# Two-layer autoencoder: summed encoder matmul with ReLU, then decoder matmul

A Trainium2 kernel in raw Bass, and a series of changes to it. Each change is traced through the code, then its result is given.

The kernel streams 128-row weight chunks through an eight-slot ring `w_raw`, 64 chunks for the encoder (four passes of 16) and 64 for the decoder (two passes of 32). ScalarE copies each chunk and its activation slice into float32r `w_hi` and `v_hi`, VectorE subtracts to get `w_lo` and `v_lo`, and TensorE adds hi·hi, hi·lo and lo·hi into eight PSUM banks. The split buffers have four slots. At the end of each pass ScalarE drains the banks with bias, through ReLU into `f_sb` for the encoder and into `out_sb` for the decoder. Hand-written semaphores (`w_loaded`, `x_loaded`, `bias_loaded`, `hi_done`, `lo_done`, `tile_multiplied`, `bank_drained`, `stored`) count DMAs, chunks and banks and order the engines.

## The reference

~~~python
import numpy as np
import jax
import jax.numpy as jnp
def _softmax(x, axis=-1):
    return jax.nn.softmax(x, axis=axis)
def _gelu(x):
    return jax.nn.gelu(x, approximate=True)
def _silu(x):
    return jax.nn.silu(x)
def _sigmoid(x):
    return jax.nn.sigmoid(x)
def _layernorm(x, axis=-1, eps=1e-05):
    m = jnp.mean(x, axis=axis, keepdims=True)
    v = jnp.var(x, axis=axis, keepdims=True)
    return (x - m) / jnp.sqrt(v + eps)
def _scatter_add(tgt, idx, src, axis=0):
    return tgt.at[idx].add(src)
def _segment_sum(src, seg, n):
    return jax.ops.segment_sum(src, seg, n)
kernel_name = 'mk_rec_standalone_d1_rec_r8_7edb0b'
def setup_inputs(seed: int=0):
    np.random.seed(seed)
    _w = jnp.asarray
    def _rec_inputs():
        import jax
        import jax.numpy as jnp
        _rk = jax.random.key(seed)
        r_x = -0.000520686 + 1.00062 * jax.random.normal(jax.random.fold_in(_rk, 1), (512, 2, 1024), jnp.float32)
        return r_x
    r_x = _rec_inputs()
    def _L0_rec_setup():
        import jax, jax.numpy as jnp
        import numpy as np
        B, L, D, F = (1024, 2, 1024, 4096)
        key = jax.random.key(seed)
        k1, k2, k3 = jax.random.split(key, 3)
        scale = 1.0 / np.sqrt(D)
        x = jax.random.normal(k1, (B, L, D), dtype=jnp.float32)
        W_enc = jax.random.normal(k2, (L, D, F), dtype=jnp.float32) * scale
        b_enc = jnp.zeros((F,), dtype=jnp.float32)
        W_dec = jax.random.normal(k3, (L, F, D), dtype=jnp.float32) * scale
        b_dec = jnp.zeros((L, D), dtype=jnp.float32)
        return {'x': x, 'W_enc': W_enc, 'b_enc': b_enc, 'W_dec': W_dec, 'b_dec': b_dec}
    _L0_rec_all = _L0_rec_setup()
    _L0_rec_in = {k: v for k, v in _L0_rec_all.items() if k in ('W_enc', 'b_enc', 'W_dec', 'b_dec')}
    del _L0_rec_all
    return {'r_x': r_x, 'L0_rec_W_enc': _L0_rec_in['W_enc'], 'L0_rec_b_enc': _L0_rec_in['b_enc'], 'L0_rec_W_dec': _L0_rec_in['W_dec'], 'L0_rec_b_dec': _L0_rec_in['b_dec']}
def reference(r_x, L0_rec_W_enc, L0_rec_b_enc, L0_rec_W_dec, L0_rec_b_dec):
    import jax
    import jax.numpy as jnp
    def _L0_rec_ref(x, W_enc, b_enc, W_dec, b_dec):
        import jax, jax.numpy as jnp
        import numpy as np
        B, L, D, F = (1024, 2, 1024, 4096)
        f = jax.nn.relu(jnp.einsum('bld,ldf->bf', x, W_enc) + b_enc)
        x_hat = jnp.einsum('bf,lfd->bld', f, W_dec) + b_dec
        return x_hat
    y = _L0_rec_ref(r_x, L0_rec_W_enc, L0_rec_b_enc, L0_rec_W_dec, L0_rec_b_dec)
    return y
_drawn_inputs = setup_inputs
def setup_inputs(seed=0):
    import zlib
    import numpy as np
    out = dict(_drawn_inputs(seed))
    spreads = {'L0_rec_b_enc': (0.0, 0.1), 'L0_rec_b_dec': (0.0, 0.1)}
    factors = {}
    for name, (base, spread) in spreads.items():
        noise = np.random.default_rng([zlib.crc32(name.encode()), seed]).standard_normal(out[name].shape)
        drawn = base * np.exp(spread * noise) if base else spread * noise
        out[name] = jnp.asarray(drawn.astype(out[name].dtype))
    for name, factor in factors.items():
        out[name] = (out[name] * factor).astype(out[name].dtype)
    return out
~~~

## The kernel

This version passes the check below.

~~~python
from contextlib import ExitStack
import concourse.bass as bass
from concourse import mybir
def autoencoder_kernel(nc, xT, w_enc, b_enc, w_dec, b_dec, outT):
    F32 = mybir.dt.float32
    F32R = mybir.dt.float32r
    ACT = mybir.ActivationFunctionType
    ALU = mybir.AluOpType
    P = 128
    K, B = xT.shape
    LAYERS, F, D = w_dec.shape
    BANKS = 8
    W = BANKS * P
    ENC_K, DEC_K = K // P, F // P
    ENC_PASSES, DEC_PASSES = F // W, LAYERS * D // W
    assert D == W and B == 512
    ENC_CHUNKS = ENC_PASSES * ENC_K
    SPLIT = 4
    RAW = 8
    AHEAD = SPLIT - 1
    assert ENC_K % RAW == 0 and DEC_K % RAW == 0 and RAW % SPLIT == 0
    ENC_ROUNDS, DEC_ROUNDS = ENC_K // RAW, DEC_K // RAW
    DEC_FIRST = ENC_PASSES * ENC_ROUNDS
    w_enc = w_enc.rearrange("l d f -> (l d) f")
    with ExitStack() as ctx:
        def sbuf(name, shape, dt=F32):
            return ctx.enter_context(nc.sbuf_tensor(name, shape, dt))
        def sem(name):
            return ctx.enter_context(nc.semaphore(name))
        x_sb = sbuf("x_sb", [P, ENC_K, B])
        f_sb = sbuf("f_sb", [P, DEC_K, B])
        w_raw = sbuf("w_raw", [P, RAW, W])
        w_hi = sbuf("w_hi", [P, SPLIT, W], F32R)
        w_lo = sbuf("w_lo", [P, SPLIT, W], F32R)
        v_hi = sbuf("v_hi", [P, SPLIT, B], F32R)
        v_lo = sbuf("v_lo", [P, SPLIT, B], F32R)
        out_sb = sbuf("out_sb", [P, BANKS, B])
        b_enc_sb = sbuf("b_enc_sb", [P, DEC_K])
        b_dec_sb = sbuf("b_dec_sb", [P, DEC_PASSES * BANKS])
        sums = ctx.enter_context(nc.psum_tensor("sums", [P, BANKS, B], F32))
        w_loaded = [sem(f"w_loaded{s}") for s in range(RAW)]
        x_loaded = [sem(f"x_loaded{j}") for j in range(ENC_K)]
        bias_loaded = sem("bias_loaded")
        hi_done = sem("hi_done")
        lo_done = sem("lo_done")
        tile_multiplied = sem("tile_multiplied")
        bank_drained = sem("bank_drained")
        stored = [sem(f"stored{m}") for m in range(BANKS)]
        block = ctx.enter_context(nc.Block())
        @block.sync
        def _(sp):
            def load_w(src, rounds, j):
                if type(rounds) is not int or rounds * RAW + j >= RAW:
                    sp.wait_ge(lo_done, rounds * RAW + (j - RAW + 1))
                sp.dma_start(w_raw[:, j % RAW, :], src).then_inc(w_loaded[j % RAW], 16)
            def store(h):
                for m in range(BANKS):
                    sp.wait_ge(bank_drained, (ENC_PASSES + h) * BANKS + m + 1)
                    row = (h * BANKS + m) * P
                    sp.dma_start(outT[row:row + P, :], out_sb[:, m, :]).then_inc(stored[m], 16)
            for j in range(ENC_K):
                sp.dma_start(x_sb[:, j, :], xT[j * P:(j + 1) * P, :]).then_inc(x_loaded[j], 16)
                load_w(w_enc[j * P:(j + 1) * P, 0:W], 0, j)
            sp.dma_start(b_enc_sb[:], b_enc).then_inc(bias_loaded, 16)
            sp.dma_start(b_dec_sb[:], b_dec).then_inc(bias_loaded, 16)
            with sp.Fori(1, ENC_PASSES) as g:
                for j in range(ENC_K):
                    load_w(w_enc[j * P:(j + 1) * P, bass.ds(g * W, W)], g * ENC_ROUNDS, j)
            for h in range(DEC_PASSES):
                first = DEC_FIRST + h * DEC_ROUNDS
                for j in range(RAW):
                    load_w(w_dec[h, j * P:(j + 1) * P, :], first, j)
                if h > 0:
                    store(h - 1)
                with sp.Fori(1, DEC_ROUNDS) as r:
                    for j in range(RAW):
                        load_w(w_dec[h, bass.ds(r * (RAW * P) + j * P, P), :], r + first, j)
            store(DEC_PASSES - 1)
            for m in range(BANKS):
                sp.wait_ge(stored[m], DEC_PASSES * 16)
        @block.scalar
        def _(act):
            def hi(v, rounds, j):
                act.wait_ge(w_loaded[j % RAW], (rounds + (j // RAW + 1)) * 16)
                if type(rounds) is not int or rounds * RAW + j >= SPLIT:
                    act.wait_ge(tile_multiplied, rounds * (RAW * BANKS) + (j + 1 - SPLIT) * BANKS)
                nc.scalar.copy(v_hi[:, j % SPLIT, :], v)
                nc.scalar.copy(w_hi[:, j % SPLIT, :], w_raw[:, j % RAW, :]).then_inc(hi_done, 1)
            def hi_x(rounds, j):
                act.wait_ge(x_loaded[j], 16)
                hi(x_sb[:, j, :], rounds, j)
            def drain_encoder(g, rounds):
                act.wait_ge(bias_loaded, 32)
                for m in range(BANKS):
                    act.wait_ge(tile_multiplied, rounds * (RAW * BANKS) + (m + 1 - BANKS))
                    tile = g * BANKS + m
                    nc.scalar.activation(f_sb[:, bass.ds(tile, 1), :], sums[:, m:m + 1, :], ACT.Relu,
                                         bias=b_enc_sb[:, bass.ds(tile, 1)]).then_inc(bank_drained, 1)
            def drain_decoder(h):
                rounds = DEC_FIRST + (h + 1) * DEC_ROUNDS
                for m in range(BANKS):
                    act.wait_ge(tile_multiplied, rounds * (RAW * BANKS) + (m + 1 - BANKS))
                    if h > 0:
                        act.wait_ge(stored[m], h * 16)
                    tile = h * BANKS + m
                    nc.scalar.activation(out_sb[:, m, :], sums[:, m, :], ACT.Identity,
                                         bias=b_dec_sb[:, tile:tile + 1]).then_inc(bank_drained, 1)
            for j in range(AHEAD):
                hi_x(0, j)
            with act.Fori(0, ENC_PASSES - 1) as g:
                for j in range(AHEAD, ENC_K):
                    hi_x(g * ENC_ROUNDS, j)
                for j in range(AHEAD):
                    hi_x((g + 1) * ENC_ROUNDS, j)
                drain_encoder(g, (g + 1) * ENC_ROUNDS)
            for j in range(AHEAD, ENC_K):
                hi_x((ENC_PASSES - 1) * ENC_ROUNDS, j)
            act.wait_ge(bank_drained, (ENC_PASSES - 1) * BANKS)
            for j in range(AHEAD):
                hi(f_sb[:, j, :], DEC_FIRST, j)
            drain_encoder(ENC_PASSES - 1, DEC_FIRST)
            act.wait_ge(bank_drained, ENC_PASSES * BANKS)
            for h in range(DEC_PASSES):
                first = DEC_FIRST + h * DEC_ROUNDS
                for j in range(AHEAD, RAW):
                    hi(f_sb[:, j, :], first, j)
                with act.Fori(1, DEC_ROUNDS) as r:
                    for j in range(RAW):
                        hi(f_sb[:, bass.ds(r * RAW + j, 1), :], r + first, j)
                if h + 1 < DEC_PASSES:
                    for j in range(AHEAD):
                        hi(f_sb[:, j, :], first + DEC_ROUNDS, j)
                drain_decoder(h)
        @block.vector
        def _(dve):
            def lo(v, rounds, j):
                dve.wait_ge(hi_done, rounds * RAW + (j + 1))
                nc.vector.tensor_tensor(v_lo[:, j % SPLIT, :], v, v_hi[:, j % SPLIT, :].bitcast(F32),
                                        ALU.subtract)
                nc.vector.tensor_tensor(w_lo[:, j % SPLIT, :], w_raw[:, j % RAW, :],
                                        w_hi[:, j % SPLIT, :].bitcast(F32),
                                        ALU.subtract).then_inc(lo_done, 1)
            with dve.Fori(0, ENC_PASSES) as g:
                for j in range(ENC_K):
                    lo(x_sb[:, j, :], g * ENC_ROUNDS, j)
            for h in range(DEC_PASSES):
                first = DEC_FIRST + h * DEC_ROUNDS
                with dve.Fori(0, DEC_ROUNDS) as r:
                    for j in range(RAW):
                        lo(f_sb[:, bass.ds(r * RAW + j, 1), :], r + first, j)
        @block.tensor
        def _(pe):
            def multiply(rounds, j, start=False, stop=False, drained=None):
                pe.wait_ge(hi_done, rounds * RAW + (j + 1))
                pe.wait_ge(lo_done, rounds * RAW + (j + 1))
                s = j % SPLIT
                for m in range(BANKS):
                    if drained is not None:
                        pe.wait_ge(bank_drained, drained + (m + 1))
                    cols = slice(m * P, (m + 1) * P)
                    out = sums[:, m, :]
                    nc.tensor.matmul(out, w_hi[:, s, cols], v_hi[:, s, :], start=start, stop=False)
                    nc.tensor.matmul(out, w_hi[:, s, cols], v_lo[:, s, :], start=False, stop=False)
                    nc.tensor.matmul(out, w_lo[:, s, cols], v_hi[:, s, :], start=False,
                                     stop=stop).then_inc(tile_multiplied, 1)
            multiply(0, 0, start=True)
            with pe.Fori(0, ENC_PASSES) as g:
                for j in range(1, ENC_K):
                    multiply(g * ENC_ROUNDS, j, stop=j == ENC_K - 1)
                multiply((g + 1) * ENC_ROUNDS, 0, start=True, drained=g * BANKS)
            for h in range(DEC_PASSES):
                first = DEC_FIRST + h * DEC_ROUNDS
                if h > 0:
                    multiply(first, 0, start=True, drained=(ENC_PASSES + h - 1) * BANKS)
                for j in range(1, RAW):
                    multiply(first, j)
                with pe.Fori(1, DEC_ROUNDS - 1) as r:
                    for j in range(RAW):
                        multiply(r + first, j)
                for j in range(RAW):
                    multiply(first + DEC_ROUNDS - 1, j, stop=j == RAW - 1)
def kernel(r_x, L0_rec_W_enc, L0_rec_b_enc, L0_rec_W_dec, L0_rec_b_dec):
    import numpy as np
    import concourse.bacc as bacc
    from concourse.bass_utils import run_bass_kernel_spmd
    x, w_enc, b_enc, w_dec, b_dec = (np.asarray(a) for a in (
        r_x, L0_rec_W_enc, L0_rec_b_enc, L0_rec_W_dec, L0_rec_b_dec))
    batch, layers, width = x.shape
    arrays = {
        "xT": np.ascontiguousarray(x.reshape(batch, layers * width).T),
        "w_enc": np.ascontiguousarray(w_enc),
        "b_enc": np.ascontiguousarray(b_enc.reshape(-1, 128).T),
        "w_dec": np.ascontiguousarray(w_dec),
        "b_dec": np.ascontiguousarray(b_dec.reshape(-1, 128).T),
    }
    nc = bacc.Bacc("TRN2", target_bir_lowering=False, num_devices=1)
    args = [nc.dram_tensor(name, a.shape, mybir.dt.from_np(a.dtype), kind="ExternalInput").ap()
            for name, a in arrays.items()]
    out = nc.dram_tensor("outT", (layers * width, batch), mybir.dt.float32, kind="ExternalOutput").ap()
    autoencoder_kernel(nc, *args, out)
    result = run_bass_kernel_spmd(nc, [arrays], core_ids=[0])
    outT = result.results[0]["outT"]
    return np.ascontiguousarray(outT.T).reshape(batch, layers, width)
~~~

## The check

Each version is built for the chip and then run in the instruction-level simulator with its race detector on. The run must end, and the outputs must be finite and agree with the reference within bounds. A version can fail by a data race (a PSUM bank conflict among them), a semaphore race, a deadlock, NaN or inf, wrong values, a read of memory that it has not written, or a refusal by the build. The simulator fills memory that was never written with NaN and refuses most reads of bytes that still belong to an earlier tile.

## Change 1, to the kernel above

~~~diff
--- before.py
+++ after.py
@@ -14,11 +14,13 @@
     ENC_K, DEC_K = K // P, F // P
     ENC_PASSES, DEC_PASSES = F // W, LAYERS * D // W
     assert D == W and B == 512
-    ENC_CHUNKS = ENC_PASSES * ENC_K
     SPLIT = 4
     RAW = 8
     AHEAD = SPLIT - 1
     assert ENC_K % RAW == 0 and DEC_K % RAW == 0 and RAW % SPLIT == 0
+    PIECES = 4
+    PIECE = W // PIECES
+    WARM = 6
     ENC_ROUNDS, DEC_ROUNDS = ENC_K // RAW, DEC_K // RAW
     DEC_FIRST = ENC_PASSES * ENC_ROUNDS
     w_enc = w_enc.rearrange("l d f -> (l d) f")
@@ -35,12 +37,18 @@
         v_hi = sbuf("v_hi", [P, SPLIT, B], F32R)
         v_lo = sbuf("v_lo", [P, SPLIT, B], F32R)
         out_sb = sbuf("out_sb", [P, BANKS, B])
+        zeros = sbuf("zeros", [P, B], mybir.dt.bfloat16)
         b_enc_sb = sbuf("b_enc_sb", [P, DEC_K])
         b_dec_sb = sbuf("b_dec_sb", [P, DEC_PASSES * BANKS])
         sums = ctx.enter_context(nc.psum_tensor("sums", [P, BANKS, B], F32))
         w_loaded = [sem(f"w_loaded{s}") for s in range(RAW)]
         x_loaded = [sem(f"x_loaded{j}") for j in range(ENC_K)]
         bias_loaded = sem("bias_loaded")
+        piece_loaded = [sem(f"piece_loaded{q}") for q in range(PIECES - 1)]
+        hi_begun = sem("hi_begun")
+        hi_helped = sem("hi_helped")
+        lo_begun = sem("lo_begun")
+        zeros_set = sem("zeros_set")
         hi_done = sem("hi_done")
         lo_done = sem("lo_done")
         tile_multiplied = sem("tile_multiplied")
@@ -60,7 +68,13 @@
                     sp.dma_start(outT[row:row + P, :], out_sb[:, m, :]).then_inc(stored[m], 16)
             for j in range(ENC_K):
                 sp.dma_start(x_sb[:, j, :], xT[j * P:(j + 1) * P, :]).then_inc(x_loaded[j], 16)
-                load_w(w_enc[j * P:(j + 1) * P, 0:W], 0, j)
+                if j > 0:
+                    load_w(w_enc[j * P:(j + 1) * P, 0:W], 0, j)
+                else:
+                    for q in range(PIECES):
+                        cols = slice(q * PIECE, (q + 1) * PIECE)
+                        sp.dma_start(w_raw[:, 0, cols], w_enc[0:P, cols]).then_inc(
+                            piece_loaded[q] if q < PIECES - 1 else w_loaded[0], 16)
             sp.dma_start(b_enc_sb[:], b_enc).then_inc(bias_loaded, 16)
             sp.dma_start(b_dec_sb[:], b_dec).then_inc(bias_loaded, 16)
             with sp.Fori(1, ENC_PASSES) as g:
@@ -105,15 +119,23 @@
                     tile = h * BANKS + m
                     nc.scalar.activation(out_sb[:, m, :], sums[:, m, :], ACT.Identity,
                                          bias=b_dec_sb[:, tile:tile + 1]).then_inc(bank_drained, 1)
-            for j in range(AHEAD):
+            act.wait_ge(x_loaded[0], 16)
+            nc.scalar.copy(v_hi[:, 0, 0:B // 2], x_sb[:, 0, 0:B // 2]).then_inc(hi_begun, 1)
+            for q in range(1, PIECES):
+                cols = slice(q * PIECE, (q + 1) * PIECE)
+                act.wait_ge(piece_loaded[q] if q < PIECES - 1 else w_loaded[0], 16)
+                nc.scalar.copy(w_hi[:, 0, cols], w_raw[:, 0, cols]).then_inc(
+                    hi_begun if q < PIECES - 1 else hi_done, 1)
+            for j in range(1, SPLIT):
                 hi_x(0, j)
             with act.Fori(0, ENC_PASSES - 1) as g:
-                for j in range(AHEAD, ENC_K):
+                for j in range(SPLIT, ENC_K):
                     hi_x(g * ENC_ROUNDS, j)
                 for j in range(AHEAD):
                     hi_x((g + 1) * ENC_ROUNDS, j)
                 drain_encoder(g, (g + 1) * ENC_ROUNDS)
-            for j in range(AHEAD, ENC_K):
+                hi_x((g + 1) * ENC_ROUNDS, AHEAD)
+            for j in range(SPLIT, ENC_K):
                 hi_x((ENC_PASSES - 1) * ENC_ROUNDS, j)
             act.wait_ge(bank_drained, (ENC_PASSES - 1) * BANKS)
             for j in range(AHEAD):
@@ -140,7 +162,26 @@
                 nc.vector.tensor_tensor(w_lo[:, j % SPLIT, :], w_raw[:, j % RAW, :],
                                         w_hi[:, j % SPLIT, :].bitcast(F32),
                                         ALU.subtract).then_inc(lo_done, 1)
-            with dve.Fori(0, ENC_PASSES) as g:
+            nc.vector.memset(zeros[:], 0.0).then_inc(zeros_set, 1)
+            dve.wait_ge(piece_loaded[0], 16)
+            nc.vector.tensor_copy(w_hi[:, 0, 0:PIECE], w_raw[:, 0, 0:PIECE]).then_inc(hi_helped, 1)
+            dve.wait_ge(x_loaded[0], 16)
+            nc.vector.tensor_copy(v_hi[:, 0, B // 2:], x_sb[:, 0, B // 2:]).then_inc(hi_helped, 1)
+            dve.wait_ge(hi_begun, 1)
+            dve.wait_ge(hi_helped, 2)
+            nc.vector.tensor_tensor(v_lo[:, 0, :], x_sb[:, 0, :], v_hi[:, 0, :].bitcast(F32),
+                                    ALU.subtract).then_inc(lo_begun, 1)
+            for q in range(PIECES):
+                cols = slice(q * PIECE, (q + 1) * PIECE)
+                if 0 < q < PIECES - 1:
+                    dve.wait_ge(hi_begun, q + 1)
+                elif q == PIECES - 1:
+                    dve.wait_ge(hi_done, 1)
+                nc.vector.tensor_tensor(w_lo[:, 0, cols], w_raw[:, 0, cols], w_hi[:, 0, cols].bitcast(F32),
+                                        ALU.subtract).then_inc(lo_begun if q < PIECES - 1 else lo_done, 1)
+            for j in range(1, ENC_K):
+                lo(x_sb[:, j, :], 0, j)
+            with dve.Fori(1, ENC_PASSES) as g:
                 for j in range(ENC_K):
                     lo(x_sb[:, j, :], g * ENC_ROUNDS, j)
             for h in range(DEC_PASSES):
~~~

Chunk 0's weights arrive as four DMAs, ScalarE and VectorE share its hi split, VectorE makes its lo parts piecewise, and the split of each encoder pass's chunk `AHEAD` moves ahead of that pass's loop over chunks, at the same place in ScalarE's order of chunks. Two things are to be checked: whether `hi_done` still rises once per chunk in the order `lo` and `multiply` count, and whether `hi_begun` and `hi_helped` order every write of `v_hi` and `w_hi` slot 0 before VectorE reads it.

`hi_done` is raised by chunk 0's piece loop and by `hi`. The piece loop runs q = 1, 2, 3; q = 1 and 2 raise `hi_begun`, and only q = 3 raises `hi_done`, to 1. `hi_x(0, j)` for j = 1, 2, 3 makes it 4. Each of the three `act.Fori` trips then splits chunks 4 to 15 of pass g, 0 to 2 of pass g + 1 and, after `drain_encoder`, chunk 3: 16 increments. The closing loop adds 12. The sum 4 + 48 + 12 = 64 is in chunk order and equals `DEC_FIRST * RAW`, where the decoder's counts begin.

`v_hi` slot 0 is written in halves: ScalarE's takes `hi_begun` to 1, and VectorE's second copy takes `hi_helped` to 2. VectorE waits for both counts before `v_lo`. Piece 0 of `w_hi` is VectorE's first counted copy, so `hi_helped` at 2 covers it. Pieces 1 and 2 finish at `hi_begun` 2 and 3 and are read after `dve.wait_ge(hi_begun, q + 1)`; piece 3 is read after `hi_done` at 1. TensorE waits for `lo_done` at 1, behind all of these.

Verdict: it passes the check.

Result: the version passed the check.

## Change 2, on top of change 1

~~~diff
--- before.py
+++ after.py
@@ -14,13 +14,14 @@
     ENC_K, DEC_K = K // P, F // P
     ENC_PASSES, DEC_PASSES = F // W, LAYERS * D // W
     assert D == W and B == 512
+    ENC_CHUNKS = ENC_PASSES * ENC_K
     SPLIT = 4
     RAW = 8
     AHEAD = SPLIT - 1
     assert ENC_K % RAW == 0 and DEC_K % RAW == 0 and RAW % SPLIT == 0
     PIECES = 4
     PIECE = W // PIECES
-    WARM = 6
+    WARM = 8
     ENC_ROUNDS, DEC_ROUNDS = ENC_K // RAW, DEC_K // RAW
     DEC_FIRST = ENC_PASSES * ENC_ROUNDS
     w_enc = w_enc.rearrange("l d f -> (l d) f")
@@ -46,7 +47,6 @@
         bias_loaded = sem("bias_loaded")
         piece_loaded = [sem(f"piece_loaded{q}") for q in range(PIECES - 1)]
         hi_begun = sem("hi_begun")
-        hi_helped = sem("hi_helped")
         lo_begun = sem("lo_begun")
         zeros_set = sem("zeros_set")
         hi_done = sem("hi_done")
@@ -120,8 +120,8 @@
                     nc.scalar.activation(out_sb[:, m, :], sums[:, m, :], ACT.Identity,
                                          bias=b_dec_sb[:, tile:tile + 1]).then_inc(bank_drained, 1)
             act.wait_ge(x_loaded[0], 16)
-            nc.scalar.copy(v_hi[:, 0, 0:B // 2], x_sb[:, 0, 0:B // 2]).then_inc(hi_begun, 1)
-            for q in range(1, PIECES):
+            nc.scalar.copy(v_hi[:, 0, :], x_sb[:, 0, :]).then_inc(hi_begun, 1)
+            for q in range(PIECES):
                 cols = slice(q * PIECE, (q + 1) * PIECE)
                 act.wait_ge(piece_loaded[q] if q < PIECES - 1 else w_loaded[0], 16)
                 nc.scalar.copy(w_hi[:, 0, cols], w_raw[:, 0, cols]).then_inc(
@@ -163,19 +163,14 @@
                                         w_hi[:, j % SPLIT, :].bitcast(F32),
                                         ALU.subtract).then_inc(lo_done, 1)
             nc.vector.memset(zeros[:], 0.0).then_inc(zeros_set, 1)
-            dve.wait_ge(piece_loaded[0], 16)
-            nc.vector.tensor_copy(w_hi[:, 0, 0:PIECE], w_raw[:, 0, 0:PIECE]).then_inc(hi_helped, 1)
-            dve.wait_ge(x_loaded[0], 16)
-            nc.vector.tensor_copy(v_hi[:, 0, B // 2:], x_sb[:, 0, B // 2:]).then_inc(hi_helped, 1)
             dve.wait_ge(hi_begun, 1)
-            dve.wait_ge(hi_helped, 2)
             nc.vector.tensor_tensor(v_lo[:, 0, :], x_sb[:, 0, :], v_hi[:, 0, :].bitcast(F32),
                                     ALU.subtract).then_inc(lo_begun, 1)
             for q in range(PIECES):
                 cols = slice(q * PIECE, (q + 1) * PIECE)
-                if 0 < q < PIECES - 1:
-                    dve.wait_ge(hi_begun, q + 1)
-                elif q == PIECES - 1:
+                if q < PIECES - 1:
+                    dve.wait_ge(hi_begun, q + 2)
+                else:
                     dve.wait_ge(hi_done, 1)
                 nc.vector.tensor_tensor(w_lo[:, 0, cols], w_raw[:, 0, cols], w_hi[:, 0, cols].bitcast(F32),
                                         ALU.subtract).then_inc(lo_begun if q < PIECES - 1 else lo_done, 1)
~~~

ScalarE takes over the whole hi split of chunk 0, and VectorE's copies, `hi_helped` and its direct waits on `piece_loaded[0]` and `x_loaded[0]` are removed. Two things are to be checked: whether `hi_begun` at `q + 2` is reached only after piece `q` of `w_hi` is written, and whether VectorE's reads of `x_sb` and `w_raw` slot 0 are ordered after their DMAs through `hi_begun` and `hi_done`.

ScalarE alone raises `hi_begun`. The whole-width copy into `v_hi[:, 0, :]` makes it 1, and pieces 0, 1 and 2 of `w_hi` make it 2, 3 and 4; piece 3 raises `hi_done` to 1 instead. The Trainium skill (PSUM — Partial Sum Buffer) states that ScalarE's queue is strict FIFO, so these counts rise in that order. VectorE reads `v_hi` after `hi_begun` at 1 and piece q after `dve.wait_ge(hi_begun, q + 2)`, which asks for 2, 3 and 4. Each value is reached by the copy of exactly that piece, and piece 3 waits for `hi_done` at 1.

`x_sb` chunk 0 is awaited by ScalarE with `act.wait_ge(x_loaded[0], 16)` ahead of the copy that makes `hi_begun` 1. Each piece copy likewise follows `piece_loaded[q]` at 16, or `w_loaded[0]` at 16 for the last. Only one DMA can have raised each of these semaphores by then, since chunk 8's load into slot 0 waits for `lo_done` at 1, so 16 means that its data landed. VectorE reads a piece only after ScalarE's copy of the same bytes, hence after its DMA. No wait on `hi_helped` remains.

Verdict: it passes the check.

Result: the version passed the check.

## Change 3, on top of change 2

~~~diff
--- before.py
+++ after.py
@@ -162,21 +162,7 @@
                 nc.vector.tensor_tensor(w_lo[:, j % SPLIT, :], w_raw[:, j % RAW, :],
                                         w_hi[:, j % SPLIT, :].bitcast(F32),
                                         ALU.subtract).then_inc(lo_done, 1)
-            nc.vector.memset(zeros[:], 0.0).then_inc(zeros_set, 1)
-            dve.wait_ge(hi_begun, 1)
-            nc.vector.tensor_tensor(v_lo[:, 0, :], x_sb[:, 0, :], v_hi[:, 0, :].bitcast(F32),
-                                    ALU.subtract).then_inc(lo_begun, 1)
-            for q in range(PIECES):
-                cols = slice(q * PIECE, (q + 1) * PIECE)
-                if q < PIECES - 1:
-                    dve.wait_ge(hi_begun, q + 2)
-                else:
-                    dve.wait_ge(hi_done, 1)
-                nc.vector.tensor_tensor(w_lo[:, 0, cols], w_raw[:, 0, cols], w_hi[:, 0, cols].bitcast(F32),
-                                        ALU.subtract).then_inc(lo_begun if q < PIECES - 1 else lo_done, 1)
-            for j in range(1, ENC_K):
-                lo(x_sb[:, j, :], 0, j)
-            with dve.Fori(1, ENC_PASSES) as g:
+            with dve.Fori(0, ENC_PASSES) as g:
                 for j in range(ENC_K):
                     lo(x_sb[:, j, :], g * ENC_ROUNDS, j)
             for h in range(DEC_PASSES):
~~~

VectorE's zeroing of `zeros` and its piecewise handling of chunk 0 are removed, and its encoder loop again runs `lo` from pass 0, chunk 0. Two things are to be checked: whether `hi_done` at 1 implies that ScalarE's copies into `v_hi` and all four pieces of `w_hi` slot 0 are complete, and whether no remaining wait needs an increment of `zeros_set` or `lo_begun`.

ScalarE's five copies for chunk 0 are queued as `v_hi[:, 0, :]`, then pieces 0 to 3 of `w_hi`, and only piece 3 raises `hi_done`. The Trainium skill (PSUM — Partial Sum Buffer) says that this engine's queue is strict FIFO, and the passing kernel's `hi` rests on the same order: its `v_hi` copy has no increment and its `w_hi` copy has one. With `hi_done` at 1 the full 512 columns of `v_hi` and 1024 of `w_hi` are written. ScalarE has also waited for `x_loaded[0]`, the three `piece_loaded` semaphores and `w_loaded[0]`, so `lo` reads loaded bytes of `x_sb` and `w_raw`.

`zeros_set` and `lo_begun` lose their only increments here. TensorE starts with `multiply(0, 0, start=True)`, which waits for `hi_done` and `lo_done` at 1, and no printed wait names the other two. `zeros` is read by no instruction. `lo` raises `lo_done` once per chunk, 16 per trip over four trips, so `load_w` and `multiply` see 1 to 64 for the encoder. `hi_begun` climbs to 4 with no waiter.

Verdict: it passes the check.

Result: the version passed the check.

## Change 4, to the kernel above

~~~diff
--- before.py
+++ after.py
@@ -90,7 +90,6 @@
                 act.wait_ge(x_loaded[j], 16)
                 hi(x_sb[:, j, :], rounds, j)
             def drain_encoder(g, rounds):
-                act.wait_ge(bias_loaded, 32)
                 for m in range(BANKS):
                     act.wait_ge(tile_multiplied, rounds * (RAW * BANKS) + (m + 1 - BANKS))
                     tile = g * BANKS + m
@@ -107,6 +106,7 @@
                                          bias=b_dec_sb[:, tile:tile + 1]).then_inc(bank_drained, 1)
             for j in range(AHEAD):
                 hi_x(0, j)
+            act.wait_ge(bias_loaded, 32)
             with act.Fori(0, ENC_PASSES - 1) as g:
                 for j in range(AHEAD, ENC_K):
                     hi_x(g * ENC_ROUNDS, j)
~~~

ScalarE's wait for `bias_loaded` at 32 moves from the start of `drain_encoder` to just after the first `AHEAD` chunks are split. Two things are to be checked: whether every activation that reads `b_enc_sb` or `b_dec_sb` still follows that wait, and whether the sync engine can issue both bias loads, given `load_w`'s waits on `lo_done`, when only `AHEAD` chunks have been split.

`b_enc_sb` is read in `drain_encoder` and `b_dec_sb` in `drain_decoder`. Every call of either stands after the new wait in ScalarE's program, so the reads are ordered behind the bias loads.

The sync engine issues those loads after its first loop of 16 chunks. In that loop `load_w` waits, from j = 8 on, for `lo_done` at j − 7: 1, 2, 3 for j = 8, 9, 10, then 4 for j = 11, and 8 for j = 15. ScalarE reaches the new wait having split only chunks 0, 1 and 2, so `hi_done` is 3. VectorE makes the lo parts of those three and raises `lo_done` to 3; for chunk 3 it waits for `hi_done` at 4.

The sync engine therefore stops at j = 11, and `bias_loaded` is still 0. ScalarE needs 32 there. Its split of chunk 3, the first in `range(AHEAD, ENC_K)`, lies behind that wait. ScalarE waits for the sync engine, the sync engine for VectorE, and VectorE for ScalarE. TensorE also waits for `hi_done` at 4, and nothing can move.

Verdict: it deadlocks.

Result: the version deadlocked.

~~~text
DeadlockException: Deadlock detected!
simulate(): machine quiescent with 7 timeline(s) still parked — deadlock:
  Core 0: ACT waits for SP, SP waits for DVE, DVE waits for ACT.
  The program has branches, so an instruction said to be still to come may never run.
  Core 0: ACT is stuck at I-513 (RegisterMove, just after kernel.py:88): bias_loaded (Sem124) is 0 and must be >= 32. SP I-92 (DMACopy, kernel.py:64) would add 16, but comes 9 instructions after I-79, where SP is stuck; 1 more instruction would add to it.
  Core 0: SP is stuck at I-79 (DMACopy, kernel.py:55): lo_done (Sem126) is 3 and must be >= 4. DVE I-1229 (TensorTensor, kernel.py:140) adds 1 on each pass of its loop, and DVE is stuck in that loop at I-1243; 31 more instructions would add to it.
[cut]
~~~

## Change 5, to the kernel above

~~~diff
--- before.py
+++ after.py
@@ -107,6 +107,7 @@
                                          bias=b_dec_sb[:, tile:tile + 1]).then_inc(bank_drained, 1)
             for j in range(AHEAD):
                 hi_x(0, j)
+            act.wait_ge(bias_loaded, 32)
             with act.Fori(0, ENC_PASSES - 1) as g:
                 for j in range(AHEAD, ENC_K):
                     hi_x(g * ENC_ROUNDS, j)
~~~

A second ScalarE wait for `bias_loaded` at 32 is added after the first `AHEAD` chunks are split, and the one in `drain_encoder` stays. Two things are to be checked: whether the `lo_done` counts that `load_w` needs before the bias loads are issued can be reached without ScalarE passing the new wait, and whether `bias_loaded` holds at 32 for each later wait in `drain_encoder`.

The two bias DMAs follow the sync engine's loop `for j in range(ENC_K)`, so all 16 calls of `load_w` with `rounds` 0 must pass first. Chunks 0 to 7 need no wait; chunk j from 8 on needs `lo_done` at j − RAW + 1, up to 8 for chunk 15. One `lo_done` increment takes one call of `lo`, which waits for `hi_done` at its chunk number plus 1.

Before the new wait ScalarE runs `hi_x(0, j)` for j = 0, 1, 2 and leaves `hi_done` at 3. VectorE follows to `lo_done` = 3 and then waits for `hi_done` at 4. The sync engine loads chunks 8, 9 and 10, and for chunk 11 needs `lo_done` at 4. Chunk 3 is split only inside the `act.Fori` loop, after the wait, and `bias_loaded` stays 0 because both its DMAs lie past chunk 15. The three engines wait in a circle: ScalarE on sync, sync on VectorE, VectorE on ScalarE.

As to the later waits, no line lowers `bias_loaded`, so 32 would satisfy each of them; ScalarE never gets as far as `drain_encoder`.

Verdict: it deadlocks.

Result: the version deadlocked.

~~~text
DeadlockException: Deadlock detected!
simulate(): machine quiescent with 7 timeline(s) still parked — deadlock:
  Core 0: ACT waits for SP, SP waits for DVE, DVE waits for ACT.
  The program has branches, so an instruction said to be still to come may never run.
  Core 0: ACT is stuck at I-513 (RegisterMove, just after kernel.py:88): bias_loaded (Sem124) is 0 and must be >= 32. SP I-92 (DMACopy, kernel.py:64) would add 16, but comes 9 instructions after I-79, where SP is stuck; 1 more instruction would add to it.
  Core 0: SP is stuck at I-79 (DMACopy, kernel.py:55): lo_done (Sem126) is 3 and must be >= 4. DVE I-1231 (TensorTensor, kernel.py:141) adds 1 on each pass of its loop, and DVE is stuck in that loop at I-1245; 31 more instructions would add to it.
[cut]
~~~

## Change 6, to the kernel above

~~~diff
--- before.py
+++ after.py
@@ -90,7 +90,6 @@
                 act.wait_ge(x_loaded[j], 16)
                 hi(x_sb[:, j, :], rounds, j)
             def drain_encoder(g, rounds):
-                act.wait_ge(bias_loaded, 32)
                 for m in range(BANKS):
                     act.wait_ge(tile_multiplied, rounds * (RAW * BANKS) + (m + 1 - BANKS))
                     tile = g * BANKS + m
~~~

The wait for `bias_loaded` at 32 is removed from `drain_encoder`, and no other wait on that semaphore is added. Two things are to be checked: whether the first read of `b_enc_sb` in `drain_encoder` is ordered after its DMA by some remaining semaphore, and whether the reads of `b_dec_sb` in `drain_decoder` are ordered after theirs.

`drain_encoder` first runs in trip g = 0, after `hi_x((g + 1) * ENC_ROUNDS, j)` for j = 0, 1, 2. For j = 0, `hi` waits for `w_loaded[0]` at (2 + 1) * 16 = 48. Slot 0 has then been loaded by chunks 0, 8 and 16 only, since chunk 24 needs `lo_done` at 17; so 48 means that all 16 increments of chunk 16's load have landed. The sync engine issues that load in its `sp.Fori(1, ENC_PASSES)` loop, after both bias DMAs.

The Trainium skill (DMA: Bandwidth & Descriptors) says that a 128-partition transfer uses all 16 DMA engines, that each consumes its ring in order, and that its semaphore increment is a strongly ordered write, landing only after every earlier write from that engine. Chunk 16's increments from all 16 engines thus follow the bias data, whichever engines carried it, and `b_enc_sb` is ready.

`b_dec_sb` is loaded by the second of the two DMAs, ahead of the same chunk 16. `drain_decoder` runs later in ScalarE's program, behind that same wait. No remaining wait names `bias_loaded`.

Verdict: it passes the check.

Result: the version passed the check.

## Change 7, on top of change 2

~~~diff
--- before.py
+++ after.py
@@ -14,14 +14,13 @@
     ENC_K, DEC_K = K // P, F // P
     ENC_PASSES, DEC_PASSES = F // W, LAYERS * D // W
     assert D == W and B == 512
-    ENC_CHUNKS = ENC_PASSES * ENC_K
     SPLIT = 4
     RAW = 8
     AHEAD = SPLIT - 1
     assert ENC_K % RAW == 0 and DEC_K % RAW == 0 and RAW % SPLIT == 0
     PIECES = 4
     PIECE = W // PIECES
-    WARM = 8
+    WARM = 6
     ENC_ROUNDS, DEC_ROUNDS = ENC_K // RAW, DEC_K // RAW
     DEC_FIRST = ENC_PASSES * ENC_ROUNDS
     w_enc = w_enc.rearrange("l d f -> (l d) f")
@@ -47,6 +46,7 @@
         bias_loaded = sem("bias_loaded")
         piece_loaded = [sem(f"piece_loaded{q}") for q in range(PIECES - 1)]
         hi_begun = sem("hi_begun")
+        hi_helped = sem("hi_helped")
         lo_begun = sem("lo_begun")
         zeros_set = sem("zeros_set")
         hi_done = sem("hi_done")
@@ -120,8 +120,8 @@
                     nc.scalar.activation(out_sb[:, m, :], sums[:, m, :], ACT.Identity,
                                          bias=b_dec_sb[:, tile:tile + 1]).then_inc(bank_drained, 1)
             act.wait_ge(x_loaded[0], 16)
-            nc.scalar.copy(v_hi[:, 0, :], x_sb[:, 0, :]).then_inc(hi_begun, 1)
-            for q in range(PIECES):
+            nc.scalar.copy(v_hi[:, 0, 0:B // 2], x_sb[:, 0, 0:B // 2]).then_inc(hi_begun, 1)
+            for q in range(1, PIECES):
                 cols = slice(q * PIECE, (q + 1) * PIECE)
                 act.wait_ge(piece_loaded[q] if q < PIECES - 1 else w_loaded[0], 16)
                 nc.scalar.copy(w_hi[:, 0, cols], w_raw[:, 0, cols]).then_inc(
@@ -162,21 +162,7 @@
                 nc.vector.tensor_tensor(w_lo[:, j % SPLIT, :], w_raw[:, j % RAW, :],
                                         w_hi[:, j % SPLIT, :].bitcast(F32),
                                         ALU.subtract).then_inc(lo_done, 1)
-            nc.vector.memset(zeros[:], 0.0).then_inc(zeros_set, 1)
-            dve.wait_ge(hi_begun, 1)
-            nc.vector.tensor_tensor(v_lo[:, 0, :], x_sb[:, 0, :], v_hi[:, 0, :].bitcast(F32),
-                                    ALU.subtract).then_inc(lo_begun, 1)
-            for q in range(PIECES):
-                cols = slice(q * PIECE, (q + 1) * PIECE)
-                if q < PIECES - 1:
-                    dve.wait_ge(hi_begun, q + 2)
-                else:
-                    dve.wait_ge(hi_done, 1)
-                nc.vector.tensor_tensor(w_lo[:, 0, cols], w_raw[:, 0, cols], w_hi[:, 0, cols].bitcast(F32),
-                                        ALU.subtract).then_inc(lo_begun if q < PIECES - 1 else lo_done, 1)
-            for j in range(1, ENC_K):
-                lo(x_sb[:, j, :], 0, j)
-            with dve.Fori(1, ENC_PASSES) as g:
+            with dve.Fori(0, ENC_PASSES) as g:
                 for j in range(ENC_K):
                     lo(x_sb[:, j, :], g * ENC_ROUNDS, j)
             for h in range(DEC_PASSES):
@@ -187,7 +173,6 @@
         @block.tensor
         def _(pe):
             def multiply(rounds, j, start=False, stop=False, drained=None):
-                pe.wait_ge(hi_done, rounds * RAW + (j + 1))
                 pe.wait_ge(lo_done, rounds * RAW + (j + 1))
                 s = j % SPLIT
                 for m in range(BANKS):
@@ -199,7 +184,32 @@
                     nc.tensor.matmul(out, w_hi[:, s, cols], v_lo[:, s, :], start=False, stop=False)
                     nc.tensor.matmul(out, w_lo[:, s, cols], v_hi[:, s, :], start=False,
                                      stop=stop).then_inc(tile_multiplied, 1)
-            multiply(0, 0, start=True)
+            pe.wait_ge(zeros_set, 1)
+            for _ in range(WARM):
+                nc.tensor.matmul(sums[:, BANKS - 1, :], zeros[:, 0:P], zeros[:], start=True, stop=True)
+            for q in range(PIECES):
+                banks = range(q * PIECE // P, (q + 1) * PIECE // P)
+                if q == 0:
+                    pe.wait_ge(hi_helped, 2)
+                if q < PIECES - 1:
+                    pe.wait_ge(hi_begun, q + 1)
+                else:
+                    pe.wait_ge(hi_done, 1)
+                for m in banks:
+                    nc.tensor.matmul(sums[:, m, :], w_hi[:, 0, m * P:(m + 1) * P], v_hi[:, 0, :],
+                                     start=True, stop=False)
+                if q == 0:
+                    pe.wait_ge(lo_begun, 1)
+                for m in banks:
+                    nc.tensor.matmul(sums[:, m, :], w_hi[:, 0, m * P:(m + 1) * P], v_lo[:, 0, :],
+                                     start=False, stop=False)
+                if q < PIECES - 1:
+                    pe.wait_ge(lo_begun, q + 2)
+                else:
+                    pe.wait_ge(lo_done, 1)
+                for m in banks:
+                    nc.tensor.matmul(sums[:, m, :], w_lo[:, 0, m * P:(m + 1) * P], v_hi[:, 0, :],
+                                     start=False, stop=False).then_inc(tile_multiplied, 1)
             with pe.Fori(0, ENC_PASSES) as g:
                 for j in range(1, ENC_K):
                     multiply(g * ENC_ROUNDS, j, stop=j == ENC_K - 1)
~~~

TensorE gains warm-up matmuls and a piecewise first chunk, `multiply` drops its `hi_done` wait, ScalarE's share of chunk 0 shrinks, and VectorE's loop runs `lo` from chunk 0. Two things are to be checked: whether every column of `v_hi` and `w_hi` slot 0 is written before `lo` reads it, and whether `zeros_set`, `hi_helped` and `lo_begun` each receive the increments TensorE waits for.

For chunk 0 ScalarE copies `v_hi[:, 0, 0:B // 2]`, which is columns 0 to 255 of 512, and `w_hi` pieces q = 1, 2, 3. Piece 3 raises `hi_done` to 1. Nothing else writes slot 0 before chunk 4, whose split waits for `tile_multiplied` at 8. VectorE's loop starts with `lo(x_sb[:, 0, :], ...)`, which waits only for `hi_done` at 1. Its first `tensor_tensor` then reads all of `v_hi[:, 0, :]`, and columns 256 to 511 have never been written. The next subtraction would meet the same fault in columns 0 to 255 of `w_hi`.

TensorE waits for `zeros_set` at 1, `hi_helped` at 2 and `lo_begun` at 1 and more. The memset and every instruction that raised `lo_begun` are gone, and no line raises `hi_helped`, so TensorE would stay at its first wait.

That second fault shows only once every engine has stopped. ScalarE's chunk 0 depends only on DMAs, and VectorE's first `lo` only on ScalarE's chunk 0, neither on a TensorE count, so the read of unwritten `v_hi` comes first.

Verdict: it reads memory that it has not written, or goes out of bounds.

Result: the version read memory that it had not written, or went out of bounds.

~~~text
RuntimeError: Attempt to read data for sbuf tensor v_hi (id: 11) accessed memory that's partially uninitialized
~~~
